# A change to a kernel

A Trainium2 kernel in raw Bass for eight cores. Each change is traced through the code before it is run; then its result is given, and at the end why.

## The inputs

From the reference program:

~~~python
kernel_name = 'mk_prb_d1_jaxref_1024_2ffdf8'
def setup_inputs(seed: int = 0):
    np.random.seed(seed)
    _w = jnp.asarray
    def _L0_attn_setup():
        import jax, jax.numpy as jnp
        import numpy as np
        D_MODEL = 1024
        D_STATE = 128
        D_CONV = 4
        EXPAND = 2
        HEADDIM = 64
        D_INNER = EXPAND * D_MODEL
        NHEADS = D_INNER // HEADDIM
        CONV_DIM = D_INNER + 2 * D_STATE
        D_IN_PROJ = 2 * D_INNER + 2 * D_STATE + NHEADS
        EPS = 1e-05
        B, L = (2, 4096)
        key = jax.random.key(seed)
        ks = jax.random.split(key, 8)
        return {'x': jax.random.normal(ks[0], (B, L, D_MODEL), dtype=jnp.float32), 'in_proj_w': jax.random.normal(ks[1], (D_MODEL, D_IN_PROJ), dtype=jnp.float32) * 0.02, 'conv_w': jax.random.normal(ks[2], (D_CONV, CONV_DIM), dtype=jnp.float32) * 0.2, 'conv_b': jnp.zeros((CONV_DIM,), dtype=jnp.float32), 'norm_w': jnp.ones((D_INNER,), dtype=jnp.float32), 'out_proj_w': jax.random.normal(ks[3], (D_INNER, D_MODEL), dtype=jnp.float32) * 0.02, 'dt_bias': jax.random.normal(ks[4], (NHEADS,), dtype=jnp.float32) * 0.1, 'A_log': jax.random.normal(ks[5], (NHEADS,), dtype=jnp.float32) * 0.1, 'D': jnp.ones((NHEADS,), dtype=jnp.float32)}
    _L0_attn_in = _L0_attn_setup()
    def _L0_ffn_setup():
        import jax, jax.numpy as jnp
        import numpy as np
        NUM_EXPERTS = 8
        TOP_K = 2
        N_EMBD = 1024
        B, T = (4, 2048)
        key = jax.random.key(seed)
        k_x, k_g, k_e = jax.random.split(key, 3)
        x = jax.random.normal(k_x, (B, T, N_EMBD), dtype=jnp.float32)
        scale = 1.0 / np.sqrt(N_EMBD)
        gate_w = jax.random.uniform(k_g, (NUM_EXPERTS, N_EMBD), dtype=jnp.float32, minval=-scale, maxval=scale)
        expert_w = jax.random.uniform(k_e, (NUM_EXPERTS, N_EMBD, N_EMBD), dtype=jnp.float32, minval=-scale, maxval=scale)
        return {'x': x, 'gate_w': gate_w, 'expert_w': expert_w}
    _L0_ffn_in = _L0_ffn_setup()
    _d = {
        "L0_attn_x": _L0_attn_in["x"],
        "L0_attn_in_proj_w": _L0_attn_in["in_proj_w"],
        "L0_attn_conv_w": _L0_attn_in["conv_w"],
        "L0_attn_conv_b": _L0_attn_in["conv_b"],
        "L0_attn_norm_w": _L0_attn_in["norm_w"],
        "L0_attn_out_proj_w": _L0_attn_in["out_proj_w"],
        "L0_attn_dt_bias": _L0_attn_in["dt_bias"],
        "L0_attn_A_log": _L0_attn_in["A_log"],
        "L0_attn_D": _L0_attn_in["D"],
        "L0_ffn_gate_w": _L0_ffn_in["gate_w"],
        "L0_ffn_expert_w": _L0_ffn_in["expert_w"],
    }
    _x0 = _d["L0_attn_x"]
    _d["L0_attn_x"] = jax.random.normal(jax.random.fold_in(jax.random.key(seed), 1), (8, 2048, 1024), dtype=_x0.dtype)
    del _x0
    return _d
~~~

## The kernel

This version passes the check below. Parts that the changes do not touch are left out, as marked.

~~~python
import numpy as np
import ml_dtypes
import concourse.bass as bass
import concourse.mybir as mybir
from concourse.bass_utils import run_bass_kernel_spmd
from contextlib import ExitStack
F32 = mybir.dt.float32
BF16 = mybir.dt.bfloat16
U32 = mybir.dt.uint32
I32 = mybir.dt.int32
BF = ml_dtypes.bfloat16
AF = mybir.ActivationFunctionType
ALU = mybir.AluOpType
AX = mybir.AxisListType
L = 2048
D = 1024
DI = 2048
NH = 32
HP = 64
NCH = 16
# ... lines 21 to 27 stand in the diff
C_CW = 0
# ... lines 29 to 34 left out
C_J128 = 210
# ... lines 36 to 51 stand in the diff
    return 8 + (n - 16) // 2, (n - 16) % 2
def z_after(n):
    return 2 * (n - 7) if n >= 8 else 0
class Ring:
# ... lines 56 to 58 left out
    def add(self, key):
        self.of[key] = self.n
        self.n += 1
def transpose_uses():
# ... lines 63 to 65 left out
    for n in range(NXU):
        if n < 8:
            r.add(("xn", 8 + n))
        if n == 11:
            r.add(("seg", 0))
# ... lines 71 to 78 stand in the diff
                   dynamic_dma_scratch_size=2048)
    d = {}
    def di(name, shape, dt):
        d[name] = nc.dram_tensor(name, shape, dt, kind="ExternalInput").ap()
    di("x", [L, D], F32)
    di("wx", [18, 128, NK * 128], F32)
    di("wz", [4, 128, NK * 512], F32)
    di("wdg", [128, NK * 40], F32)
    di("wo", [16, 128, D], F32)
    di("we", [NE, 128, NK * D], F32)
# ... lines 89 to 95 stand in the diff
    tp = transpose_uses()
    with ExitStack() as top:
        E = top.enter_context
        def sem(name):
            return E(nc.semaphore(name))
        cf_ld = sem("cf_ld")
        id_ld = sem("id_ld")
        cb_ld = sem("cb_ld")
# ... lines 104 to 111 left out
        xn_act = sem("xn_act")
        xn_pool = sem("xn_pool")
        xn_tr = sem("xn_tr")
# ... lines 115 to 117 left out
        xh_mm = sem("xh_mm")
# ... lines 119 to 123 left out
        sx_st = [sem("sx_st%d" % i) for i in range(3)]
# ... lines 125 to 131 stand in the diff
        dt_a = sem("dt_a")
# ... lines 133 to 140 left out
        rank_ev = sem("rank_ev")
# ... lines 142 to 150 stand in the diff
        ys_st = [sem("ys_st%d" % i) for i in range(3)]
# ... lines 152 to 178 left out
        def at(name, cols, dt, off):
            return nc.alloc_sbuf_tensor_at(name, [128, cols], dt, offset=off)
        o = base
        CF = at("CF", C_END, F32, o)
        o += C_END * 4 + 56
        o = (o + 63) // 64 * 64
        CB = at("CB", B_END, BF16, o)
# ... lines 186 to 198 left out
        PU1 = at("PU1", NCH, U32, o)
# ... lines 200 to 207 stand in the diff
        o += 64
# ... lines 209 to 228 left out
        BGO = o
# ... lines 230 to 232 left out
        ZST = [at("ZST%d" % i, 512, BF16, BGO + 6144 + i * 1024)
               for i in range(2)]
        o += L * 4
        XNO = o
        XN = at("XN", NK * L, BF16, XNO)
# ... lines 238 to 243 left out
        def room(k, e):
            return WEO + (k * NE + e) * D * 2
# ... lines 246 to 248 left out
        XNT = [at("XNT%d" % i, D, BF16, room(i % 8, 6 + i // 8))
# ... lines 250 to 255 left out
        LOG = at("LOG", 128, F32, r)
        EQ = at("EQ", 128, F32, r + 512)
        PRI = at("PRI", 128, F32, r + 1024)
        M1 = at("M1", 128, F32, r + 1536)
        r = room(5, 5)
        M2 = at("M2", 128, F32, r)
# ... lines 262 to 269 stand in the diff
        TOP2 = at("TOP2", NCH, F32, r + 1344)
        MXP = at("MXP", NCH, F32, r + 1408)
        DLT = at("DLT", NCH, F32, r + 1472)
        NCNT = at("NCNT", 8, F32, r + 1536)
# ... lines 274 to 283 stand in the diff
        p += 3 * 2048
        WZO = p
        WZ = [at("WZ%d" % i, NK * 512, BF16, p + i * 8192) for i in range(2)]
        p += 16384
        XB = [at("XB%d" % i, 1028, BF16, p + i * 2112) for i in range(2)]
# ... lines 289 to 308 stand in the diff
            size = cols * (4 if dt == F32 else 2)
# ... lines 310 to 334 left out
        PA = E(nc.psum_tensor([128, 2048], F32))
        PT = E(nc.psum_tensor([128, 1024], F32))
        PZ = E(nc.psum_tensor([128, 1024], F32))
        PTB = PT[:].bitcast(BF16)
        ident = CB[:, B_ID:B_ID + 128]
        def v3(ap, a):
            return ap.rearrange("p (a b) -> p a b", a=a)
        def mid(ap, n, m):
            return ap.to_broadcast([128, m, n]).transpose([0, 2, 1])
        def inner(ap, n, m):
            return ap.to_broadcast([128, n, m])
        def tpb(key, bf=False):
            b = tp.of[key] % 2
            if bf:
                return PTB[:, b * 1024:(b + 1) * 1024]
            return PT[:, b * 512:(b + 1) * 512]
        STORED = [n for n in range(NXU) if unit(n)[0] >= 2]
        sx_no = {n: i for i, n in enumerate(STORED)}
        def read_out(key):
            kind, i = key
            if kind == "xn":
                return xn_ev, i + 1
            if kind == "seg":
# ... lines 358 to 364 stand in the diff
            if n >= 2:
                event, count = read_out(tp_order[n - 2])
                e.wait_ge(event, count)
        def wt_of(ft):
# ... lines 369 to 371 left out
        def silu_out(n):
            ft, half = unit(n)
# ... lines 374 to 378 left out
        def prog_sync(e):
# ... lines 380 to 382 left out
            def store_x(n):
                m = sx_no[n]
                ft, half = unit(n)
                e.wait_ge(silu, n + 1)
                e.dma_start(out=sxd[(ft - 2) * 128:(ft - 1) * 128,
                                    half * D:(half + 1) * D],
                            in_=SXF[m % 3][:]).then_inc(sx_st[m % 3], 16)
            def store_z(u):
# ... lines 391 to 401 stand in the diff
            for c in range(1, 8):
                tokens(c)
            e.dma_start(out=CF[:], in_=d["cf"]).then_inc(cf_ld, 16)
            e.dma_start(out=CB[:, 128:], in_=d["cb"][:, 128:]
# ... lines 406 to 411 stand in the diff
                if 8 <= n < NXU:
                    store_z(z_after(n - 1))
                    store_z(z_after(n - 1) + 1)
            for u in range(z_after(NXU - 1), NZU):
                store_z(u)
            def out_weights(kt):
                if kt == 0:
                    e.wait_ge(z_mm, NZU)
                if kt >= 2:
# ... lines 421 to 436 stand in the diff
                e.dma_start(out=ysd[s * 128:(s + 1) * 128, :], in_=YST[b][:]
# ... lines 438 to 444 stand in the diff
                e.dma_start_transpose(
                    out=v3(SX[b][:], 1), in_=sxd[:, c * 128:(c + 1) * 128]
# ... lines 447 to 452 stand in the diff
            def chunk_res(c):
                b = c % 3
                if c >= 3:
# ... lines 456 to 482 stand in the diff
                    chunk_x(c + 3)
                    chunk_z(c + 3)
# ... lines 485 to 491 left out
        def prog_gpsimd(e):
            def proj_weights(ft):
                b, nth = wt_of(ft)
                if nth > 1:
                    e.wait_ge(xh_mm, 16 + 2 * (ft - 3 - 8) + 2)
                e.dma_start(out=WT[b][:], in_=d["wx"][ft]
                            ).then_inc(wt_ld[b], 16)
# ... lines 499 to 503 left out
            def expert(i):
                for k in range(NK):
                    e.dma_start(out=WE[k][:, i * D:(i + 1) * D],
                                in_=d["we"][i][:, k * D:(k + 1) * D]
                                ).then_inc(we_ld, 16)
            def rstd_of(c):
                e.wait_ge(ln_st, c + 1)
                e.tensor_scalar(RSTD[:, c:c + 1], MV[:, 2 * c + 1:2 * c + 2],
                                EPS, None, ALU.add).then_inc(rstd, 1)
# ... lines 513 to 516 left out
            def shift_of(c):
# ... lines 518 to 528 stand in the diff
            e.memset(HALO[:], 0.0).then_inc(zero, 1)
# ... lines 530 to 538 left out
            for c in range(8, NCH, 2):
# ... lines 540 to 542 left out
                e.tensor_scalar(XNT[c][:], XR[c][:], MV[:, 2 * c:2 * c + 1],
                                RSTD[:, c:c + 1], ALU.subtract, ALU.mult
                                ).then_inc(xn_pool, 1)
            z_weights(0)
            for ft in (8, 9, 10):
# ... lines 548 to 578 stand in the diff
                    for i in range(3):
# ... lines 580 to 582 left out
                e.indirect_dma_start(
                    out=Y1[b][:], out_offset=None, in_=ysd,
                    in_offset=bass.IndirectOffsetOnAxis(
                        ap=PU1[:, c:c + 1], axis=0)).then_inc(y1_ld[b], 16)
                e.indirect_dma_start(
                    out=Y2[b][:], out_offset=None, in_=ysd,
                    in_offset=bass.IndirectOffsetOnAxis(
                        ap=PU2[:, c:c + 1], axis=0)).then_inc(y2_ld[b], 16)
            e.wait_ge(e_mm, NSLOT)
            gather(0)
            gather(1)
            for c in range(NCH):
                e.wait_ge(ssq, c + 1)
                e.tensor_scalar(RMS[:, c:c + 1], SS[:, c:c + 1], EPS, None,
                                ALU.add).then_inc(ms_eps, 1)
# ... lines 598 to 602 left out
        def prog_tensor(e):
            def xn_transpose(c):
                if c < 8:
                    e.wait_ge(xn_act, c + 1)
                elif c % 2:
                    e.wait_ge(xn_act, 8 + (c - 7) // 2)
# ... lines 609 to 652 left out
            def z_proj(u):
# ... lines 654 to 665 left out
                li.then_inc(z_mm, 1)
            def segments():
                e.wait_ge(dt_a, 1)
                tp_wait(e, ("seg", 0))
                e.matmul(tpb(("seg", 0)), CF[:, C_MSEG:C_MSEG + 128], DTA[:],
                         start=True, stop=True).then_inc(seg_mm, 1)
                tp_wait(e, ("seg", 1))
# ... lines 673 to 678 left out
            def ranks():
                e.wait_ge(cb_ld, 16)
                e.wait_ge(sel, 1)
                tp_wait(e, ("rank", 0))
                dst = tpb(("rank", 0))
                e.matmul(dst[:, 0:128], CB[:, B_LTS:B_LTS + 128], MSUM[:],
                         start=True, stop=False)
                for c in range(NCH - 1):
                    m = NCH - 1 - c
                    e.matmul(v3(dst[:, (c + 1) * 8:128], m),
                             CB[:, B_ONE:B_ONE + 128],
                             mid(MSUM[:, c * 8:(c + 1) * 8], m, 8),
                             start=False, stop=(c == NCH - 2))
                for c in range(NCH):
                    li = e.matmul(dst[:, 128:136], CB[:, B_ONE:B_ONE + 128],
# ... lines 694 to 699 stand in the diff
                    dt_gate(c - 1)
            for n in range(NXU):
# ... lines 702 to 710 left out
                if n == 11:
# ... lines 712 to 717 stand in the diff
                tp_wait(e, ("g", q4))
                dst = tpb(("g", q4))
                e.wait_ge(silu, 10)
                for j in range(4):
                    c = 4 * q4 + j
                    li = e.matmul(dst[:, j * 128:(j + 1) * 128],
                                  BFM[:, c * 128:(c + 1) * 128],
# ... lines 725 to 730 stand in the diff
                if s < 2:
# ... lines 732 to 738 stand in the diff
                               max_val=(NE - 1) * D)
                held = e.get_value_cache()
                for k in range(NK):
                    for j in range(2):
# ... lines 743 to 749 stand in the diff
                            (first + j * 512) * 2 + (WEO + k * 16384)).val)
                e.free_register(held.lookup(first * 2).val)
                e.free_register(held.lookup(first + 512).val)
# ... lines 753 to 760 stand in the diff
                if c == 0 and h == 0:
                    e.wait_ge(e_ev, NSLOT)
                    e.wait_ge(btm_ld, 16)
                if 2 * c + h > 0:
                    e.wait_ge(s_new, 2 * c + h)
                for j in range(2):
                    if c > 0:
                        o_ = h * 1024 + j * 512
                        e.matmul(PA[:, j * 512:(j + 1) * 512], ident,
                                 S[c % 2][:, o_:o_ + 512],
                                 start=True, stop=False)
                for j in range(2):
                    o_ = h * 1024 + j * 512
                    li = e.matmul(PA[:, j * 512:(j + 1) * 512],
                                  BTM[:, c * 128:(c + 1) * 128],
                                  DTX[c % 2][:, o_:o_ + 512],
                                  start=(c == 0), stop=True)
                li.then_inc(p_mm, 1)
            def y_half(c, h):
                if c == NCH - 1:
                    e.wait_ge(dtx, c + 1)
                    e.wait_ge(s_new, 2 * c)
                if c == 0 and h == 0:
                    e.wait_ge(g_ev, 4)
                if 2 * c + h > 0:
                    e.wait_ge(yb_ev, 2 * c + h)
                for j in range(2):
                    if c > 0:
                        o_ = h * 1024 + j * 512
                        e.matmul(PA[:, 1024 + j * 512:1536 + j * 512],
                                 CFM[:, c * 128:(c + 1) * 128],
                                 S[c % 2][:, o_:o_ + 512],
                                 start=True, stop=False)
                for j in range(2):
                    o_ = h * 1024 + j * 512
                    li = e.matmul(PA[:, 1024 + j * 512:1536 + j * 512],
                                  GT[:, c * 128:(c + 1) * 128],
                                  DTX[c % 2][:, o_:o_ + 512],
                                  start=(c == 0), stop=True)
                li.then_inc(y_mm, 1)
# ... lines 801 to 807 stand in the diff
                    li = e.transpose(PTB[:, k * 128:(k + 1) * 128],
                                     GGN[c % 2][:, k * 128:(k + 1) * 128],
                                     ident)
                    if k % 8 == 7:
                        li.then_inc(yt_tr, 1)
            def out_proj(c):
                if c == 0:
                    e.wait_ge(z_ev, NZU)
                    e.wait_ge(wo_cast, 16)
                else:
                    e.wait_ge(fin, c)
                for k in range(16):
                    if k % 8 == 0:
                        e.wait_ge(yt_ev, 2 * c + k // 8 + 1)
                    for j in range(2):
                        e.matmul(PZ[:, j * 512:(j + 1) * 512],
                                 GTT[c % 2][:, k * 128:(k + 1) * 128],
                                 WOUT[:, k * D + j * 512:
                                      k * D + (j + 1) * 512],
                                 start=(k == 0), stop=False)
                e.wait_ge(u_sum, c + 1)
                for j in range(2):
                    li = e.matmul(PZ[:, j * 512:(j + 1) * 512], ident,
# ... lines 831 to 849 stand in the diff
                e.wait_ge(nbias, n)
                e.wait_ge(x_ld[c], 16)
                e.activation(XNT[c][:], XR[c][:], AF.Identity,
                             scale=RSTD[:, c:c + 1], bias=NB[:, c:c + 1]
                             ).then_inc(xn_act, 1)
            def xn_out(c):
                e.wait_ge(xn_tr, c + 1)
# ... lines 857 to 859 left out
            def x_out(n):
                ft, half = unit(n)
                b = n % 2
                ps = PA[:, b * 1024:(b + 1) * 1024]
                e.wait_ge(xh_mm, n + 1)
                if n >= 2:
                    e.wait_ge(conv, n - 1)
                if half == 0:
                    e.copy(HALO[:, (1 + ft) * 4:(2 + ft) * 4],
                           ps[:, 1020:1024]).then_inc(halo, 1)
                    e.copy(XB[b][:, 0:4], HALO[:, 0:4])
                else:
                    e.wait_ge(halo, ft + 1)
                    e.copy(XB[b][:, 0:4], HALO[:, (1 + ft) * 4:(2 + ft) * 4])
                e.copy(XB[b][:, 4:1028], ps).then_inc(xb_ev, 1)
# ... lines 875 to 880 left out
            def x_silu(n):
# ... lines 882 to 885 left out
                e.activation(silu_out(n), ACC[n % 2][:], AF.Silu
# ... lines 887 to 895 stand in the diff
                e.wait_ge(dl_mm, NCH)
                for h in range(2):
                    src = v3(PZ[:, h * 512:h * 512 + 320], 8)
                    e.copy(v3(DTR[:], NCH)[:, h * 8:(h + 1) * 8, :],
                           src[:, :, 0:32])
                    li = e.copy(v3(LOG[:], NCH)[:, h * 8:(h + 1) * 8, :],
                                src[:, :, 32:40])
                li.then_inc(dl_ev, 1)
# ... lines 904 to 943 left out
            for u in range(z_after(NXU - 1), NZU):
                z_out(u)
            def out_weight(kt):
                e.wait_ge(wo_ld[kt % 2], 16 * (kt // 2 + 1))
# ... lines 948 to 955 stand in the diff
                    e.wait_ge(t1, 2 * (c - 1) + h + 1)
                e.copy(YB[:, h * 1024:(h + 1) * 1024],
                       PA[:, 1024:2048]).then_inc(yb_ev, 1)
# ... lines 959 to 982 left out
# ... lines 983 to 993 stand in the diff
        def prog_vector(e):
            def stats(c):
                e.wait_ge(x_ld[c], 16)
                e.drain()
                e.bn_stats(BST[:, 0:6], XR[c][:, 0:512])
                e.bn_stats(BST[:, 6:12], XR[c][:, 512:1024])
                e.drain()
                e.bn_aggr(MV[:, 2 * c:2 * c + 2], BST[:]).then_inc(ln_st, 1)
            def x_conv(n):
                ft, half = unit(n)
# ... lines 1004 to 1006 left out
                for t in range(1, 4):
                    if t > 1:
                        e.drain()
                    li = e.scalar_tensor_tensor(
# ... lines 1011 to 1013 left out
                li.then_inc(conv, 1)
            def first_of(m, mask):
                e.drain()
                e.tensor_tensor(v3(EQ[:], NCH), v3(m, NCH),
                                inner(MXP[:], NCH, 8), ALU.is_equal)
                e.drain()
# ... lines 1020 to 1022 left out
                e.drain()
# ... lines 1024 to 1053 left out
            def dt_second():
# ... lines 1055 to 1057 left out
                e.drain()
# ... lines 1059 to 1063 left out
                e.drain()
                e.reciprocal(W1[:], W1[:])
                e.drain()
# ... lines 1067 to 1071 left out
            def positions():
                e.wait_ge(rank_mm, 1)
                ps = tpb(("rank", 0))
                e.tensor_copy(NCNT[:], ps[:, 128:136])
                e.drain()
# ... lines 1077 to 1079 left out
                e.drain()
                e.reduce_sum(SLT[:], v3(CMP[:, 0:128], 8), axis=AX.X)
# ... lines 1082 to 1096 stand in the diff
                                mid(SBAS[:], NCH, 8), ALU.add
                                ).then_inc(rank_ev, 1)
                e.drain()
# ... lines 1100 to 1125 stand in the diff
                e.drain()
                e.reduce_sum(ESF[:, 0:40], v3(CMP[:], 40)[:, :, 0:7],
                             axis=AX.X)
# ... lines 1129 to 1134 stand in the diff
            e.tensor_copy(DVB[:], CF[:, C_DV:C_DV + NH])
            for n in range(NXU):
# ... lines 1137 to 1142 left out
                if n == 11:
# ... lines 1144 to 1156 stand in the diff
                                ALU.mult).then_inc(g_ev, 1)
            def slot_out(s):
                e.wait_ge(e_mm, s + 1)
# ... lines 1160 to 1164 left out
            def decay_x(c):
# ... lines 1166 to 1169 left out
                if c == 1:
                    e.wait_ge(e_mm, NSLOT)
                if c >= 2:
                    e.wait_ge(y_mm, 2 * (c - 1))
                e.tensor_tensor(v3(DTX[c % 2][:], HP), v3(SX[b][:], HP),
                                mid(DTER[:, c * NH:(c + 1) * NH], HP, NH),
                                ALU.mult).then_inc(dtx, 1)
# ... lines 1177 to 1180 left out
            def state_new(c, h):
                e.wait_ge(p_mm, 2 * c + h + 1)
                sl = slice(h * 1024, (h + 1) * 1024)
                e.tensor_tensor(v3(S[(c + 1) % 2][:, sl], 32),
                                v3(PA[:, 0:1024], 32),
                                mid(WST[:, c * NH:(c + 1) * NH], 32, NH),
                                ALU.mult).then_inc(s_new, 1)
            def decay_y(c, h):
                e.wait_ge(yb_ev, 2 * c + h + 1)
                sl = slice(h * 1024, (h + 1) * 1024)
                e.tensor_tensor(v3(T1[:, sl], 32), v3(YB[:, sl], 32),
                                mid(EC[:, c * NH:(c + 1) * NH], 32, NH),
                                ALU.mult).then_inc(t1, 1)
            def gating(c):
                b = c % 3
                e.drain()
# ... lines 1197 to 1200 left out
                e.drain()
                e.tensor_tensor(GG[c % 2][:], T2[:], SZ[b][:], ALU.mult
                                ).then_inc(gate, 1)
            def expert_sum(c):
                b = c % 3
                e.wait_ge(u1_ev, c + 1)
                e.wait_ge(y2_ld[b], 16 * (c // 3 + 1))
                if c >= 2:
                    e.wait_ge(o_mm, c - 1)
                e.scalar_tensor_tensor(U[c % 2][:], Y2[b][:], W2[:, c:c + 1],
                                       U1[:], ALU.mult, ALU.add
                                       ).then_inc(u_sum, 1)
            def finish(c):
                b = c % 3
                e.wait_ge(o_mm, c + 1)
                e.wait_ge(xc_ld[b], 16 * (c // 3 + 1))
                if c >= 2:
                    e.wait_ge(out_st[c % 2], 16 * (c // 2))
                e.tensor_tensor(OST[c % 2][:], PZ[:], XC[b][:], ALU.add
                                ).then_inc(fin, 1)
            for s in range(NSLOT):
                slot_out(s)
# ... lines 1223 to 1229 stand in the diff
                    decay_y(c, 0)
# ... lines 1231 to 1234 left out
                    gating(c)
# ... lines 1236 to 1245 stand in the diff
            blk.scalar(prog_scalar)
# ... lines 1247 to 1252 left out
def _consts(conv_w, conv_b, norm_w, dt_bias, a_log, dvec):
    pm = _perm()
    ch = np.concatenate([DI + np.arange(256), pm])
    cf = np.zeros((128, C_END), np.float32)
# ... lines 1257 to 1264 left out
    cf[:, C_J128:C_J128 + 16] = 128 * np.arange(16)
    a, b = np.meshgrid(np.arange(8), np.arange(8), indexing="ij")
    cf[:, C_LT8:C_LT8 + 64] = (b < a).reshape(-1)
# ... lines 1268 to 1274 stand in the diff
    cf[:, C_MAFT:C_MAFT + 128] = 1.0 - m64
    cf[:, C_MMID:C_MMID + 128] = m64
    cb = np.zeros((128, B_END), BF)
    cb[:, B_ID:B_ID + 128] = np.eye(128)
# ... lines 1279 to 1284 stand in the diff
                L0_attn_A_log, L0_attn_D, L0_ffn_gate_w, L0_ffn_expert_w):
    def f32(a):
        return np.asarray(a, dtype=np.float32)
# ... lines 1288 to 1294 left out
    wxbc = np.concatenate([wi[:, 2 * DI:2 * DI + 256], wi[:, DI:2 * DI][:, pm]],
                          axis=1)
    wdg = np.concatenate([wi[:, 2 * DI + 256:], f32(L0_ffn_gate_w).T], axis=1)
    we = f32(L0_ffn_expert_w).transpose(0, 2, 1)
    cf, cb = _consts(f32(L0_attn_conv_w), f32(L0_attn_conv_b),
# ... lines 1300 to 1309 left out
        cf=cf, cb=cb)
# ... lines 1311 to 1317 left out
~~~

## The check

Each version is built for the chip and then run in the instruction-level simulator with its race detector on. The run must end, and the outputs must be finite and agree with the reference within bounds. A version can fail by a data race, a semaphore race, a deadlock, NaN or inf, wrong values, a read of memory that it has not written, or a refusal by the build. The simulator fills memory that was never written with NaN and refuses most reads of bytes that still belong to an earlier tile.

## Change 1, to the kernel above

~~~diff
--- before.py
+++ after.py
@@ -21,7 +21,6 @@
 NK = 8
 NE = 8
 NSLOT = 39
-NPAD = 7
 EPS = 1e-5
 NXU = 36
 NZU = 64
@@ -36,16 +35,19 @@
 C_LT8 = 226
 C_LE8 = 290
 C_IOTS = 354
-C_IOTP = 394
-C_MSEG = 402
-C_MAFT = 530
-C_MMID = 658
-C_END = 786
+C_J128S = 394
+C_IOTP = 434
+C_CHK = 435
+C_MSEG = 451
+C_MAFT = 579
+C_MMID = 707
+C_END = 835
 B_ID = 0
 B_LTS = 128
 B_ONE = 256
 B_MLE = 384
-B_END = 512
+B_IOT = 512
+B_END = 640
 def unit(n):
     if n < 16:
         return n % 8, n // 8
@@ -71,8 +73,12 @@
             r.add(("seg", 1))
         if n == 12:
             r.add(("rank", 0))
+        if n == 16:
+            r.add(("ids", 0))
     for q in range(4):
         r.add(("g", q))
+    for s in range(NSLOT):
+        r.add(("slot", s))
     return r
 def build_nc():
     nc = bass.Bass("TRN2", target_bir_lowering=False,
@@ -89,7 +95,7 @@
     di("cf", [128, C_END], F32)
     di("cb", [128, B_END], BF16)
     out = nc.dram_tensor("out", [L, D], F32, kind="ExternalOutput").ap()
-    xsd = nc.dram_tensor("xsd", [NSLOT * 128, D], BF16, kind="Internal").ap()
+    xnd = nc.dram_tensor("xnd", [L, D], BF16, kind="Internal").ap()
     ysd = nc.dram_tensor("ysd", [NSLOT * 128, D], BF16, kind="Internal").ap()
     sxd = nc.dram_tensor("sxd", [DI, L], BF16, kind="Internal").ap()
     szd = nc.dram_tensor("szd", [NCH, 128, DI], BF16, kind="Internal").ap()
@@ -125,7 +131,7 @@
         btm_ld = sem("btm_ld")
         z_mm = sem("z_mm")
         z_ev = sem("z_ev")
-        z_st = [sem("z_st%d" % i) for i in range(3)]
+        z_st = [sem("z_st%d" % i) for i in range(4)]
         a_neg = sem("a_neg")
         dt_abs = sem("dt_abs")
         dt_sp = sem("dt_sp")
@@ -142,9 +148,14 @@
         route = sem("route")
         zero = sem("zero")
         mhalf = sem("mhalf")
-        xs_sc = sem("xs_sc")
+        xnd_st = sem("xnd_st")
+        hot = sem("hot")
+        ids_mm = sem("ids_mm")
+        ids_ev = sem("ids_ev")
         g_mm = sem("g_mm")
         g_ev = sem("g_ev")
+        st_tr = sem("st_tr")
+        st_ev = sem("st_ev")
         xs_ld = [sem("xs_ld%d" % i) for i in range(3)]
         e_mm = sem("e_mm")
         e_ev = sem("e_ev")
@@ -200,8 +211,8 @@
         o += 64
         PU2 = at("PU2", NCH, U32, o)
         o += 64
-        PADU = at("PADU", 16, U32, o)
-        o += 64
+        IDX = at("IDX", 40, U32, o)
+        o += 192
         ESI = at("ESI", 64, I32, o)
         o += 256
         SS = at("SS", NCH, F32, o)
@@ -262,8 +273,8 @@
         LG2 = at("LG2", 128, F32, r + 512)
         POS = at("POS", 128, F32, r + 1024)
         MSUM = at("MSUM", 128, BF16, r + 1536)
-        PADF = at("PADF", 8, F32, r + 1792)
-        ANEG = at("ANEG", NH, F32, r + 1856)
+        ANEG = at("ANEG", NH, F32, r + 1792)
+        POSF = at("POSF", 32, F32, r + 1920)
         r = room(6, 5)
         CMP = at("CMP", 320, F32, r)
         TOP1 = at("TOP1", NCH, F32, r + 1280)
@@ -274,10 +285,16 @@
         SLT = at("SLT", 8, F32, r + 1568)
         SBAS = at("SBAS", 8, F32, r + 1600)
         SINC = at("SINC", 8, F32, r + 1632)
-        GAP = at("GAP", 8, F32, r + 1664)
-        GBAS = at("GBAS", 8, F32, r + 1696)
         ESF = at("ESF", 64, F32, r + 1728)
         E2 = at("E2", 512, BF16, room(7, 5))
+        r = room(7, 5) + 1024
+        SLOT = at("SLOT", 32, F32, r)
+        OFFS = at("OFFS", 32, F32, r + 128)
+        IDF = at("IDF", 40, F32, r + 256)
+        HIT = at("HIT", 320, BF16, room(0, 5))
+        HOTP = [at("HOTP%d" % i, D, BF16, room(1 + i, 5)) for i in range(2)]
+        HOTV = [at("HOTV%d" % i, 640, BF16, room(3, 5) if i else
+                   room(0, 5) + 768) for i in range(2)]
         p = o
         WT += [at("WT%d" % (8 + i), NK * 128, BF16, p + i * 2048)
                for i in range(3)]
@@ -289,20 +306,22 @@
         p += 2 * 2112
         ACC = [at("ACC%d" % i, D, F32, p + i * 4096) for i in range(2)]
         p += 8192
-        ZST += [at("ZST2", 512, BF16, p)]
-        p += 1024
+        ZST += [at("ZST%d" % i, 512, BF16, p + (i - 2) * 1024)
+                for i in (2, 3)]
+        p += 2 * 1024
         assert p <= nc.sbuf_usable_end, (p, nc.sbuf_usable_end)
-        XTT = [at("XTT%d" % i, D, BF16, o + i * 2048) for i in range(3)]
+        XST = [at("XST%d" % i, D, BF16, o + i * 2048) for i in range(3)]
         q = WZO
         WOS = [at("WOS%d" % i, D, F32, q + i * 4096) for i in range(2)]
         q += 8192
+        XTT = [at("XTT%d" % i, D, BF16, q + i * 2048) for i in range(2)]
+        q += 2 * 2048
         YST = [at("YST%d" % i, D, BF16, q + i * 2048) for i in range(3)]
         q += 3 * 2048
-        SXO = [q]
-        q += 4096
-        SZO = [q]
-        q += 4096
-        assert q <= p
+        SXO = [q, q + 4096]
+        SZO = [q + 8192]
+        q += 3 * 4096
+        assert q <= nc.sbuf_usable_end
         w = WEO
         def rooms(name, n, cols, dt, first=()):
             nonlocal w
@@ -358,7 +377,11 @@
                 return (seg_exp, wst_ev)[i], 1
             if kind == "rank":
                 return rank_ev, 1
-            return g_ev, i + 1
+            if kind == "ids":
+                return ids_ev, 1
+            if kind == "g":
+                return g_ev, i + 1
+            return st_ev, i + 1
         tp_order = list(tp.of)
         def tp_wait(e, key):
             n = tp.of[key]
@@ -391,11 +414,21 @@
                 blk, c = u // 16, u % 16
                 e.wait_ge(z_ev, u + 1)
                 e.dma_start(out=szd[c, :, blk * 512:(blk + 1) * 512],
-                            in_=ZST[u % 3][:]).then_inc(z_st[u % 3], 16)
+                            in_=ZST[u % 4][:]).then_inc(z_st[u % 4], 16)
             def all_stored():
                 for i in range(3):
                     e.wait_ge(sx_st[i], 16 * (11 if i < 2 else 10))
-                    e.wait_ge(z_st[i], 16 * (22 if i < 1 else 21))
+                for i in range(4):
+                    e.wait_ge(z_st[i], 16 * 16)
+            def store_tokens(c):
+                if c < 8:
+                    e.wait_ge(xn_act, c + 1)
+                elif c % 2:
+                    e.wait_ge(xn_act, 8 + (c - 7) // 2)
+                else:
+                    e.wait_ge(xn_pool, (c - 6) // 2)
+                e.dma_start(out=xnd[c * 128:(c + 1) * 128, :], in_=XNT[c][:]
+                            ).then_inc(xnd_st, 16)
             tokens(0)
             e.dma_start(out=CB[:, 0:128], in_=d["cb"][:, 0:128]
                         ).then_inc(id_ld, 16)
@@ -406,6 +439,8 @@
                         ).then_inc(cb_ld, 16)
             for c in range(8, NCH):
                 tokens(c)
+            for c in range(NCH):
+                store_tokens(c)
             for n in range(NXU + 1):
                 if n >= 1 and n - 1 in sx_no:
                     store_x(n - 1)
@@ -421,16 +456,6 @@
                     e.wait_ge(wo_cast, kt - 1)
                 e.dma_start(out=WOS[kt % 2][:], in_=d["wo"][kt]
                             ).then_inc(wo_ld[kt % 2], 16)
-            def slot_in(s):
-                b = s % 3
-                if s == 0:
-                    e.wait_ge(xs_sc, 16 * (NPAD + 32))
-                    e.wait_ge(xh_mm, NXU)
-                if s >= 3:
-                    e.wait_ge(e_mm, s - 2)
-                e.dma_start_transpose(out=v3(XTT[b][:], NK),
-                                      in_=xsd[s * 128:(s + 1) * 128, :]
-                                      ).then_inc(xs_ld[b], 16)
             def slot_out(s):
                 b = s % 3
                 e.wait_ge(e_ev, s + 1)
@@ -438,7 +463,7 @@
                             ).then_inc(ys_st[b], 16)
             def chunk_x(c):
                 b = c % 3
-                if c == 1:
+                if c == 2:
                     e.wait_ge(e_mm, NSLOT)
                 if c >= 3:
                     e.wait_ge(xd, c - 2)
@@ -447,6 +472,8 @@
                 ).then_inc(sx_ld[b], 16)
             def chunk_z(c):
                 b = c % 3
+                if c == 1:
+                    e.wait_ge(e_mm, NSLOT)
                 if c >= 3:
                     e.wait_ge(gate, c - 2)
                 e.dma_start(out=SZ[b][:], in_=szd[c]).then_inc(sz_ld[b], 16)
@@ -456,27 +483,22 @@
                     e.wait_ge(fin, c - 2)
                 e.dma_start(out=XC[b][:], in_=d["x"][c * 128:(c + 1) * 128, :]
                             ).then_inc(xc_ld[b], 16)
-            slot_in(0)
-            slot_in(1)
-            slot_in(2)
             all_stored()
             e.dma_start_transpose(out=v3(BTM[:], NCH), in_=BFM[:]
                                   ).then_inc(btm_ld, 16)
             for s in range(NSLOT):
                 if s < 16:
                     out_weights(s)
-                if s + 3 < NSLOT:
-                    slot_in(s + 3)
-                if s == 20:
+                if s == 24:
                     chunk_x(0)
                     chunk_z(0)
+                    chunk_x(1)
                 slot_out(s)
-            chunk_x(1)
             chunk_z(1)
+            chunk_x(2)
+            chunk_z(2)
             chunk_res(0)
             chunk_res(1)
-            chunk_x(2)
-            chunk_z(2)
             chunk_res(2)
             for c in range(NCH):
                 if c + 3 < NCH:
@@ -518,11 +540,18 @@
                 e.tensor_scalar(NB[:, c:c + 1], MV[:, 2 * c:2 * c + 1],
                                 RSTD[:, c:c + 1], -1.0, ALU.mult, ALU.mult
                                 ).then_inc(nbias, 1)
-            def scatter(rows, at_):
+            def slot_in(s):
+                if s == 0:
+                    e.wait_ge(ids_ev, 2)
+                    e.wait_ge(xnd_st, 16 * NCH)
+                    e.wait_ge(xh_mm, NXU)
+                if s >= 3:
+                    e.wait_ge(st_tr, s - 2)
                 e.indirect_dma_start(
-                    out=xsd, out_offset=bass.IndirectOffsetOnAxis(
-                        ap=at_, axis=0),
-                    in_=XNT[rows][:], in_offset=None).then_inc(xs_sc, 16)
+                    out=XST[s % 3][:], out_offset=None, in_=xnd,
+                    in_offset=bass.IndirectOffsetOnAxis(
+                        ap=IDX[:, s:s + 1], axis=0)
+                ).then_inc(xs_ld[s % 3], 16)
             e.dma_start(out=WDG[:], in_=d["wdg"]).then_inc(wdg_ld, 16)
             proj_weights(0)
             proj_weights(1)
@@ -548,31 +577,29 @@
                 proj_weights(ft)
             e.wait_ge(xn_act, 12)
             e.wait_ge(xn_pool, 4)
-            for i in range(4):
-                expert(i)
+            expert(0)
+            expert(1)
             z_weights(1)
-            e.wait_ge(route, 1)
-            for c in range(NCH):
-                scatter(c, PU1[:, c:c + 1])
-                scatter(c, PU2[:, c:c + 1])
-            for j in range(NPAD):
-                scatter(j, PADU[:, j:j + 1])
+            expert(2)
+            expert(3)
+            e.wait_ge(xn_tr, NCH)
+            e.wait_ge(xnd_st, 16 * NCH)
+            expert(6)
+            expert(7)
             proj_weights(11)
             z_weights(2)
             expert(4)
             proj_weights(12)
             e.wait_ge(dec, 1)
-            e.wait_ge(route, 2)
+            e.wait_ge(ids_ev, 2)
             expert(5)
-            e.wait_ge(xs_sc, 16 * (NPAD + 32))
-            proj_weights(13)
-            expert(6)
-            proj_weights(14)
-            expert(7)
-            proj_weights(15)
+            for ft in range(13, 16):
+                proj_weights(ft)
             z_weights(3)
             proj_weights(16)
             proj_weights(17)
+            for s in range(NSLOT):
+                slot_in(s)
             def gather(c):
                 b = c % 3
                 if c == 0:
@@ -694,6 +721,18 @@
                                   MSUM[:, c * 8:(c + 1) * 8],
                                   start=(c == 0), stop=(c == NCH - 1))
                 li.then_inc(rank_mm, 1)
+            def slot_ids():
+                tp_wait(e, ("ids", 0))
+                dst = tpb(("ids", 0))[:, 0:80]
+                for g in range(4):
+                    e.wait_ge(hot, g + 1)
+                    for i in range(8):
+                        li = e.matmul(dst, HOTP[g % 2][:, i * 128:
+                                                       (i + 1) * 128],
+                                      HOTV[g % 2][:, i * 80:(i + 1) * 80],
+                                      start=(g == 0 and i == 0),
+                                      stop=(g == 3 and i == 7))
+                    li.then_inc(ids_mm, 1)
             for c in range(8):
                 xn_transpose(c)
                 if c >= 1:
@@ -712,6 +751,8 @@
                     segments()
                 if n == 12:
                     ranks()
+                if n == 16:
+                    slot_ids()
             for u in range(z_after(NXU - 1), NZU):
                 z_proj(u)
             for q4 in range(4):
@@ -725,6 +766,15 @@
                                   CFM[:, c * 128:(c + 1) * 128],
                                   start=True, stop=True)
                 li.then_inc(g_mm, 1)
+            def slot_transpose(s):
+                e.wait_ge(xs_ld[s % 3], 16 * (s // 3 + 1))
+                tp_wait(e, ("slot", s))
+                dst = tpb(("slot", s), True)
+                for k in range(NK):
+                    li = e.transpose(dst[:, k * 128:(k + 1) * 128],
+                                     XST[s % 3][:, k * 128:(k + 1) * 128],
+                                     ident)
+                li.then_inc(st_tr, 1)
             def slot_expert(s):
                 if s == 0:
                     e.wait_ge(we_ld, 16 * NK * NE)
@@ -732,7 +782,7 @@
                     e.wait_ge(acc0, NXU - 1 + s)
                 else:
                     e.wait_ge(e_ev, s - 1)
-                e.wait_ge(xs_ld[s % 3], 16 * (s // 3 + 1))
+                e.wait_ge(st_ev, s + 1)
                 reg = e.alloc_register("slot%d" % s)
                 e.reg_load(reg, ESI[0:1, s:s + 1])
                 first = e.snap(reg, donate=True, min_val=0,
@@ -743,7 +793,7 @@
                         li = e.matmul(
                             PA[:, (s % 2) * 1024 + j * 512:
                                (s % 2) * 1024 + (j + 1) * 512],
-                            XTT[s % 3][:, k * 128:(k + 1) * 128],
+                            XTT[s % 2][:, k * 128:(k + 1) * 128],
                             WE[k][:, bass.ds(first + j * 512, 512)],
                             start=(k == 0), stop=(k == NK - 1))
                         e.free_register(held.lookup(
@@ -753,8 +803,11 @@
                 e.free_register(held.lookup((first + 512) * 2).val)
                 e.free_register(reg)
                 li.then_inc(e_mm, 1)
-            e.wait_ge(route, 2)
+            e.wait_ge(route, 1)
+            slot_transpose(0)
             for s in range(NSLOT):
+                if s + 1 < NSLOT:
+                    slot_transpose(s + 1)
                 slot_expert(s)
             def p_half(c, h):
                 e.wait_ge(dtx, c + 1)
@@ -801,7 +854,7 @@
             def y_transpose(c):
                 e.wait_ge(ggn, c + 1)
                 if c == 0:
-                    e.wait_ge(g_ev, 4)
+                    e.wait_ge(st_ev, NSLOT)
                 else:
                     e.wait_ge(yt_ev, 2 * c)
                 for k in range(16):
@@ -831,19 +884,16 @@
                                   U[c % 2][:, j * 512:(j + 1) * 512],
                                   start=False, stop=True)
                 li.then_inc(o_mm, 1)
-            for c in range(NCH + 1):
-                if c < NCH - 1:
-                    p_half(c, 0)
-                if c < NCH:
-                    y_half(c, 0)
-                if c >= 1:
+            for c in range(NCH + 2):
+                for h in range(2):
+                    if c < NCH - 1:
+                        p_half(c, h)
+                    if c < NCH:
+                        y_half(c, h)
+                if 1 <= c <= NCH:
                     y_transpose(c - 1)
-                if c < NCH - 1:
-                    p_half(c, 1)
-                if c < NCH:
-                    y_half(c, 1)
-                if c >= 1:
-                    out_proj(c - 1)
+                if c >= 2:
+                    out_proj(c - 2)
         def prog_scalar(e):
             def normalise(c):
                 n = c + 1 if c < 8 else 8 + (c - 7) // 2
@@ -887,9 +937,9 @@
                              ).then_inc(silu, 1)
             def z_out(u):
                 e.wait_ge(z_mm, u + 1)
-                if u >= 3:
-                    e.wait_ge(z_st[u % 3], 16 * (u // 3))
-                e.activation(ZST[u % 3][:],
+                if u >= 4:
+                    e.wait_ge(z_st[u % 4], 16 * (u // 4))
+                e.activation(ZST[u % 4][:],
                              PZ[:, (u % 2) * 512:(u % 2 + 1) * 512], AF.Silu
                              ).then_inc(z_ev, 1)
             def dt_out():
@@ -948,8 +998,18 @@
                 e.activation(WOUT[:, kt * D:(kt + 1) * D], WOS[kt % 2][:],
                              AF.Identity, scale=CF[:, C_NW + kt:C_NW + kt + 1]
                              ).then_inc(wo_cast, 1)
-            for kt in range(16):
-                out_weight(kt)
+            def slot_t_out(s):
+                e.wait_ge(st_tr, s + 1)
+                if s >= 2:
+                    e.wait_ge(e_mm, s - 1)
+                e.copy(XTT[s % 2][:], tpb(("slot", s), True)
+                       ).then_inc(st_ev, 1)
+            slot_t_out(0)
+            for s in range(NSLOT):
+                if s + 1 < NSLOT:
+                    slot_t_out(s + 1)
+                if 2 <= s < 18:
+                    out_weight(s - 2)
             def y_out(c, h):
                 e.wait_ge(y_mm, 2 * c + h + 1)
                 if c >= 1:
@@ -983,11 +1043,11 @@
             for c in range(NCH + 1):
                 if c < NCH:
                     y_out(c, 0)
+                    y_out(c, 1)
                 if c >= 1:
                     yt_out(c - 1, 0)
                     yt_out(c - 1, 1)
                 if c < NCH:
-                    y_out(c, 1)
                     weigh(c)
                     square(c)
                     gate_norm(c)
@@ -1082,15 +1142,10 @@
                 e.drain()
                 e.tensor_tensor(v3(CMP[:, 0:64], 8), mid(SLT[:], 8, 8),
                                 v3(CF[:, C_LT8:C_LT8 + 64], 8), ALU.mult)
-                e.scalar_tensor_tensor(GAP[:], SLT[:], 128.0, NCNT[:],
-                                       ALU.mult, ALU.subtract)
                 e.drain()
                 e.reduce_sum(SBAS[:], v3(CMP[:, 0:64], 8), axis=AX.X)
-                e.tensor_tensor(v3(CMP[:, 64:128], 8), mid(GAP[:], 8, 8),
-                                v3(CF[:, C_LT8:C_LT8 + 64], 8), ALU.mult)
                 e.drain()
                 e.tensor_tensor(SINC[:], SBAS[:], SLT[:], ALU.add)
-                e.reduce_sum(GBAS[:], v3(CMP[:, 64:128], 8), axis=AX.X)
                 e.tensor_scalar(SBAS[:], SBAS[:], 128.0, None, ALU.mult)
                 e.drain()
                 e.tensor_tensor(v3(POS[:], NCH), v3(ps[:, 0:128], NCH),
@@ -1100,26 +1155,11 @@
                 e.tensor_tensor(M1[:], M1[:], POS[:], ALU.mult)
                 e.tensor_tensor(M2[:], M2[:], POS[:], ALU.mult)
                 e.drain()
-                e.reduce_sum(TOP1[:], v3(M1[:], NCH), axis=AX.X)
-                e.reduce_sum(TOP2[:], v3(M2[:], NCH), axis=AX.X)
-                e.drain()
-                e.tensor_copy(PU1[:], TOP1[:])
-                e.tensor_copy(PU2[:], TOP2[:])
-                e.tensor_tensor(v3(CMP[:, 0:56], NPAD), mid(GBAS[:], NPAD, 8),
-                                inner(CF[:, C_IOTP:C_IOTP + NPAD], NPAD, 8),
-                                ALU.is_le)
-                e.drain()
-                e.tensor_tensor(v3(CMP[:, 0:56], NPAD), v3(CMP[:, 0:56], NPAD),
-                                mid(NCNT[:], NPAD, 8), ALU.mult)
-                e.drain()
-                e.reduce_sum(PADF[:, 0:NPAD], v3(CMP[:, 0:56], NPAD),
-                             axis=AX.X)
-                e.drain()
-                e.tensor_tensor(PADF[:, 0:NPAD], PADF[:, 0:NPAD],
-                                CF[:, C_IOTP:C_IOTP + NPAD], ALU.add)
-                e.drain()
-                e.tensor_copy(PADU[:, 0:NPAD], PADF[:, 0:NPAD]
-                              ).then_inc(route, 1)
+                e.reduce_sum(POSF[:, 0:16], v3(M1[:], NCH), axis=AX.X)
+                e.reduce_sum(POSF[:, 16:32], v3(M2[:], NCH), axis=AX.X)
+                e.drain()
+                e.tensor_copy(PU1[:], POSF[:, 0:16])
+                e.tensor_copy(PU2[:], POSF[:, 16:32])
                 e.tensor_tensor(v3(CMP[:], 40), mid(SINC[:], 40, 8),
                                 inner(CF[:, C_IOTS:C_IOTS + 40], 40, 8),
                                 ALU.is_le)
@@ -1129,6 +1169,43 @@
                 e.drain()
                 e.tensor_scalar(ESI[:, 0:40], ESF[:, 0:40], float(D),
                                 None, ALU.mult).then_inc(route, 1)
+            def one_hot(g):
+                i8 = slice(g * 8, (g + 1) * 8)
+                e.drain()
+                e.tensor_tensor(v3(CMP[:], 8), inner(POSF[:, i8], 8, 40),
+                                mid(CF[:, C_J128S:C_J128S + 40], 8, 40),
+                                ALU.is_ge)
+                e.drain()
+                e.reduce_sum(SLOT[:, i8], v3(CMP[:], 8), axis=AX.X)
+                e.drain()
+                e.scalar_tensor_tensor(OFFS[:, i8], SLOT[:, i8], -128.0,
+                                       POSF[:, i8], ALU.mult, ALU.add)
+                e.tensor_tensor(v3(HIT[:], 8), inner(SLOT[:, i8], 8, 40),
+                                mid(CF[:, C_IOTS:C_IOTS + 40], 8, 40),
+                                ALU.is_equal)
+                if g >= 2:
+                    e.wait_ge(ids_mm, g - 1)
+                e.drain()
+                e.tensor_tensor(v3(HOTP[g % 2][:], 8),
+                                inner(OFFS[:, i8], 8, 128),
+                                mid(CB[:, B_IOT:B_IOT + 128], 8, 128),
+                                ALU.is_equal)
+                hv = v3(HOTV[g % 2][:], 8)
+                e.tensor_scalar(hv[:, :, 0:40], v3(HIT[:], 8),
+                                CF[:, C_IOTP:C_IOTP + 1], None, ALU.mult)
+                c0 = C_CHK + (g % 2) * 8
+                e.tensor_tensor(hv[:, :, 40:80], v3(HIT[:], 8),
+                                inner(CF[:, c0:c0 + 8], 8, 40), ALU.mult
+                                ).then_inc(hot, 1)
+            def ids_out():
+                e.wait_ge(ids_mm, 4)
+                ps = tpb(("ids", 0))
+                e.tensor_copy(IDF[:], ps[:, 0:40])
+                e.drain()
+                e.scalar_tensor_tensor(IDF[:], ps[:, 40:80], 128.0, IDF[:],
+                                       ALU.mult, ALU.add).then_inc(ids_ev, 1)
+                e.drain()
+                e.tensor_copy(IDX[:], IDF[:]).then_inc(ids_ev, 1)
             for c in range(NCH):
                 stats(c)
             e.wait_ge(cf_ld, 16)
@@ -1144,13 +1221,20 @@
                     dt_third()
                 if n == 12:
                     positions()
+                if n == 13:
+                    e.wait_ge(cb_ld, 16)
+                if 13 <= n < 17:
+                    one_hot(n - 13)
+                if n == 17:
+                    ids_out()
             for q4 in range(4):
                 e.wait_ge(g_mm, q4 + 1)
                 if q4 == 0:
                     e.wait_ge(cb_ld, 16)
                     for i in range(3):
                         e.wait_ge(sx_st[i], 16 * (11 if i < 2 else 10))
-                        e.wait_ge(z_st[i], 16 * (22 if i < 1 else 21))
+                    for i in range(4):
+                        e.wait_ge(z_st[i], 16 * 16)
                 e.tensor_tensor(v3(GT[:, q4 * 512:(q4 + 1) * 512], 4),
                                 v3(tpb(("g", q4)), 4),
                                 mid(CB[:, B_MLE:B_MLE + 128], 4, 128),
@@ -1223,7 +1307,7 @@
                 if s == 35:
                     decay_x(0)
                     skip_x(0)
-            for c in range(NCH + 1):
+            for c in range(NCH + 2):
                 if c < NCH - 1:
                     state_new(c, 0)
                 if c < NCH:
@@ -1236,10 +1320,10 @@
                 if c + 1 < NCH:
                     decay_x(c + 1)
                     skip_x(c + 1)
-                if c < NCH:
-                    expert_sum(c)
-                if c >= 1:
-                    finish(c - 1)
+                if 1 <= c <= NCH:
+                    expert_sum(c - 1)
+                if c >= 2:
+                    finish(c - 2)
         with nc.Block() as blk:
             blk.tensor(prog_tensor)
             blk.vector(prog_vector)
@@ -1268,7 +1352,9 @@
     cf[:, C_LE8:C_LE8 + 64] = (b <= a).reshape(-1)
     cf[:, C_IOTS:C_IOTS + 40] = np.arange(40)
     j = np.arange(128)
-    cf[:, C_IOTP:C_IOTP + 8] = j[:, None] + 128 * np.arange(8)[None]
+    cf[:, C_J128S:C_J128S + 40] = 128 * (1 + np.arange(40))
+    cf[:, C_IOTP] = j
+    cf[:, C_CHK:C_CHK + 16] = np.arange(16)
     le = (j[:, None] <= j[None, :]).astype(np.float32)
     m64 = np.repeat((j <= 64).astype(np.float32)[:, None], 128, 1)
     cf[:, C_MSEG:C_MSEG + 128] = le - m64
@@ -1279,6 +1365,7 @@
     cb[:, B_LTS:B_LTS + 128] = j[:, None] < j[None, :]
     cb[:, B_ONE:B_ONE + 128] = 1
     cb[:, B_MLE:B_MLE + 128] = le
+    cb[:, B_IOT:B_IOT + 128] = j[None, :]
     return cf, cb
 def make_inputs(L0_attn_x, L0_attn_in_proj_w, L0_attn_conv_w, L0_attn_conv_b,
                 L0_attn_norm_w, L0_attn_out_proj_w, L0_attn_dt_bias,
~~~

### Trace

1. The hunks, in order.
- Constants: `NPAD` goes; `C_J128S`, one-column `C_IOTP`, `C_CHK`, `B_IOT` arrive; `C_END` is 835, `B_END` 640.
- `transpose_uses`: key `ids` and 39 `slot` keys on the two PT banks.
- DRAM `xnd` replaces `xsd`.
- Semaphores `xnd_st`, `hot`, `ids_mm`, `ids_ev`, `st_tr`, `st_ev`; `z_st` becomes four.
- SBUF: `IDX` for `PADU`; `POSF`, `SLOT`, `OFFS`, `IDF`, `HIT`, `HOTP`, `HOTV` in column-5 rooms; `ZST3`, `XST`; `XTT`, `YST`, `SXO`, `SZO` move.
- sync: `store_tokens` added, `slot_in` removed, chunk loads reordered.
- gpsimd: scatters become gathers; expert order changes.
- tensor: `slot_ids`, `slot_transpose`; final loop staggered to `NCH + 2`.
- scalar: `slot_t_out`, interleaved `out_weight`, reordered final loop.
- vector: padding code removed, `one_hot` and `ids_out` added, `expert_sum` and `finish` delayed.

2. Constants. 394+40=434, +1=435, +16=451, +128=579, 707, 835: no overlap. `B_IOT` fills columns 512..639 with 0..127, exact in bf16, and the `CB[:, 128:]` load covers it. The vector engine waits `cb_ld` at n=13 before reading it.

3. Room sizes, 2048 bytes each. `HIT` is 640 bytes and `HOTV0` starts at 768, ending at 768+1280=2048. Each `HOTP` is 2048. `MSUM` ends at 1792, `ANEG` at 1920, `POSF` at 2048. In room(7,5), `E2` ends at 1024, `SLOT` 1152, `OFFS` 1280, `IDF` 1440. All fit. Which earlier scratch shares rooms (0..3,5) stands in omitted lines. One visible reader of dt data is the segment matmul on `DTA`; tensor issues it before `ranks`, and `positions` waits `rank_mm`, so it is finished before n=13, MATMULs completing in program order by the Trainium skill's TensorE page.

4. Tail layout relative to `WZO`: WZ 0..16384, XB to 20608, ACC to 28800, ZST2/3 to 30848. The new overlay is WOS 0..8192, XTT to 12288, YST to 18432, SX0 to 22528, SX1 to 26624, SZ0 to 30720, which stays below the old `p`. Growth is about 196+256+128+1024 bytes; the total cannot be formed from the printed lines.

5. Does the overlay race?
- XTT lies on WZ1. Scalar writes it after `st_tr` 1, and tensor transposes after every `z_proj`.
- YST2 lies on XB0. The vector engine last reads XB0 in `x_conv(34)` and drains in `x_conv(35)` before its own `slot_out`, and `slot_expert` waits `acc0`.
- SX0, SX1 and SZ0 lie on XB, ACC and ZST2/3. Sync has waited `silu` 36 through `store_x(35)`, `all_stored`, and `e_ev` 24.
- `z_st`: 64 stores over four is 16 each, matching `16 * 16`.
- `chunk_x(2)` and `chunk_z(1)`, the first in rooms, each wait `e_mm` NSLOT.

6. BTM no longer follows `slot_in(0)` with its `xh_mm` wait. Is it early? `all_stored` includes all 64 z stores, and `silu` 36 was waited, so every x and z matmul is complete.

7. Token stores. c=9 waits `xn_act` 9, c=15 waits 12, c=8 waits `xn_pool` 1, c=14 waits 4. `XNT` occupies expert columns 6 and 7; `expert(6)` and `expert(7)` come after `xn_tr` NCH and `xnd_st` 256. The shared semaphore is only awaited at its full total, so the skill's DMA warning on partial counts does not bite.

8. One-hot arithmetic. `SLOT` counts thresholds 128, 256, ... not above the position, so position 300 gives 2, and `OFFS` is 300-256=44. Groups 0,1 hold the first choice for chunks 0..7 and 8..15, groups 2,3 the second; `(g % 2) * 8` gives the right chunk. The matmul gives row `OFFS`, column `SLOT`: p in 0..39, chunk in 40..79. `IDX` = 128*chunk + p, at most 2047. Unfilled positions give 0, a legal row; nothing gathers their outputs. All bf16 operands are integers up to 127 or ones, so sums are exact.

9. Ordering in `one_hot`. Drains separate each dependent pair. g=2 waits `ids_mm` 1, g=3 waits 2, before rewriting HOTP and HOTV. `hot` is on the last write of an in-order engine. Deadlock? Tensor at n=16 waits `hot` 1 and 2, made at n=13 and 14. Vector at n=15 waits `ids_mm` 1, needing only those. `hot` 4 needs conv of unit 16, whose matmul precedes `slot_ids`. No cycle appears in printed lines; the z order inside an iteration is omitted.

10. PT banks. `ids` waits `wst_ev`, two keys earlier. It is one accumulation group of 32 consecutive matmuls, 80 columns, with `start` once. The first `ids_ev` rides the second PSUM read, so `g` 1 reuses the bank safely. Each vector instruction takes one PSUM tensor. `slot` 0 and 1 wait `g_ev` 3 and 4; slot s waits `st_ev` s-1. The bf16 transposes write eight dense 128-wide blocks, 2 KiB, one bank, in even runs.

11. Column 5: `expert(5)` waits `dec` and `ids_ev` 2. The second increment follows all one-hot use and `ids_mm` 4, so HOTP's readers are done. ESF and POSF were read earlier on vector, with drains after. The `route` total falls from 2 to 1 and tensor now waits 1, which is the ESI write. PU1 and PU2 precede it, and gpsimd has passed `ids_ev` before gathering.

12. Slot pipeline. `slot_in(3)` waits `st_tr` 1 before rewriting XST0. Scalar rewrites XTT0 for s=2 after `e_mm` 1. Expert s waits `st_ev` s+1. The last trip, s=38, gathers into XST[2] with count 16*13. Sync's `out_weights(2)` waits `wo_cast` 1, which scalar gives after `slot_t_out(3)`, needing `st_tr` 4 and `e_mm` 2. Tensor transposes slot 3 after expert 1, which needs no third store. At a middle s, expert s-1 needs `e_ev` s-2, hence a store of slot s-6. The chain advances.

13. Final loop, c=5. Tensor does p and y of 5, transposes 4, projects 3. `y_half(5,1)` needs `yb_ev` 11, from scalar's early `y_out(5,0)`. Transpose 4 needs `ggn` 5 from scalar's c=4. Projection 3 needs `fin` 3 and `u_sum` 4, both from vector's c=4, where `finish(2)` needs projection 2 from tensor's c=4. GTT reuse: projection 2 precedes transpose 4 on tensor. At c=17 only projection 15 and `finish(15)` remain.

14. The delayed `expert_sum` could starve scalar's `weigh(c)` through the single U1. The printed side closes it: `expert_sum(c-1)` needs `u1_ev` c, set in scalar's c-1, plus `o_mm` c-2 from tensor's c-1. `weigh`'s own waits are omitted. Sync issues chunk c+3 before storing c, so `decay_x(c+3)`, ahead of `finish(c)`, is fed. `y_transpose(0)` now waits `st_ev` NSLOT before taking both PT banks.

15. Weighing. No printed line yields a fault. The riskiest new access is HIT, HOTP and HOTV over column-5 rooms, closed toward the experts by `e.wait_ge(ids_ev, 2)`; their earlier tenants are unseen, and so is the space total. The forecast is a pass.

Verdict before the run: it passes the check (chance of passing: 75 in 100).

### Result

The version passed the check. It also gave the right result on a Trainium2 chip.

## Why change 1 passed

A near version deadlocked:

~~~text
DeadlockException: Deadlock detected!
simulate(): machine quiescent with 5 timeline(s) still parked — deadlock:
  Core 0: PE is stuck at I-1947 (EventSemaphore, just before kernel.py:774): route (Sem172) is 1 and must be >= 2. Everything found on this core that adds to it has run; DVE I-6061 (TensorScalarPtr, kernel.py:1170) is the last in program order.
  Core 0: PL is stuck at I-8108 (EventSemaphore, just before kernel.py:550): st_tr (Sem181) is 0 and must be >= 1. PE I-1957 (Matmult, kernel.py:774) would add 1, but comes 10 instructions after I-1947, where PE is stuck; 38 more instructions would add to it.
[cut]
~~~

From that version to this one:

~~~diff
--- before.py
+++ after.py
@@ -804,5 +804,5 @@
                 e.free_register(reg)
                 li.then_inc(e_mm, 1)
-            e.wait_ge(route, 2)
+            e.wait_ge(route, 1)
             slot_transpose(0)
             for s in range(NSLOT):
~~~

The version holds at the rebalanced `route` count. The old vector code incremented it twice, at the `PADU` copy and at the `ESI` write. The change deletes the first with the padding code, so only `None, ALU.mult).then_inc(route, 1)` on `ESI` remains. The one wait left in the printed lines is tensor's `e.wait_ge(route, 1)`; gpsimd's waits on 1 and 2 are gone, replaced for the gathers by `ids_ev` 2. The rule comes from the code: a `wait_ge` above the sum of all increments never passes.

The near version differs only in keeping `e.wait_ge(route, 2)`. Its message says `route` "is 1 and must be >= 2" and everything that adds to it has run. PE stopped at I-1947, ten instructions before I-1957, which would first add to `st_tr`, so gpsimd's `slot_in(3)`, needing `st_tr` 1, parked as well. The value 1 is sufficient for the data: the remaining increment sits on the `ESI` write itself, which `reg_load` reads.

The gather's other orders close on printed lines: `ids_ev` 2 follows the `IDX` write, and `xnd_st` is awaited at its full 256. The earlier tenants of rooms (0..3,5), where `HIT`, `HOTP` and `HOTV` lie, are not printed. The chip run was also right.

The trace in hindsight. Step 11 decided it: "The `route` total falls from 2 to 1 and tensor now waits 1" is the exact line the near version lacks.

Step 4 is false where it says the overlay "stays below the old `p`". Relative to `WZO` the old `p` was 28800+1024 = 29824; the overlay ends at 30720, 896 bytes above it, and is below only the new `p`, 30848. The assert now tests `nc.sbuf_usable_end`.

Steps 3, 9, 14 and 15 said that they rest on omitted lines (room tenants, z order, `weigh`'s waits, space total); step 12's "a store of slot s-6" also needs vector's `slot_out`, partly omitted. The build and the pass settle the space total and, in the simulator, the other doubts.

To carry over. When a change deletes a block that increments a semaphore, recount the remaining increments against every wait left on it, and check that the remaining increment still covers the write the waiter needs, as one on that write itself does or, for a compute write, one on a later compute instruction of the same engine.
